# A change to a kernel

A Trainium2 kernel in Tile for eight cores. Each change is traced through the code before it is run; then its result is given, and at the end why.

## The inputs

From the reference program:

~~~python
kernel_name = 'mk_adj_resnorm_d1_adj_r2_fb7ef5'
~~~

The reference program's inputs, by name, type and shape, before any split over the cores:

~~~text
x: bfloat16 [128, 128, 384]
adj: bfloat16 [128, 128, 128]
L0_gnn_Wl: bfloat16 [2, 384, 384]
L0_gnn_bl: bfloat16 [2, 384]
L0_gnn_Ws: bfloat16 [2, 384, 384]
L0_gnn_bs: bfloat16 [2, 384]
L0_gnn_Wr: bfloat16 [2, 384, 384]
L0_gnn_br: bfloat16 [2, 384]
L0_gnn_ln_w: bfloat16 [2, 384]
L0_gnn_ln_b: bfloat16 [2, 384]
~~~

## The kernel

This version passes the check below.

~~~python
import math
import concourse.bass as bass
import concourse.tile as tile
from concourse import mybir
from concourse.kernels.custom_comms.operand import get_peer_info
from concourse.libnrt import PhysicalAddress, logical_to_physical_core_id
AF = mybir.ActivationFunctionType
ALU = mybir.AluOpType
AX = mybir.AxisListType
F32 = mybir.dt.float32
BF16 = mybir.dt.bfloat16
NB = 16
G = 4
NG = NB // G
P = 128
D = 384
C = 3
L = 2
def input_shard_spec():
    return {
        "x": (("core_a", "core_b", "hbm"), None, None),
        "adj": (("core_a", "core_b", "hbm"), None, None),
    }
ORDER = [(0, 0), (1, 0), (2, 0), (0, 1), (3, 0), (1, 1), (2, 1), (3, 1)]
NU = len(ORDER)
PIECES = [(0, 0, 4), (1, 0, 2), (1, 2, 2), (2, 0, 2), (2, 2, 2), (3, 0, 2), (3, 2, 2)]
KAPPA = 2.0 ** -16
ALPHA = KAPPA / math.sqrt(D * 1e-12)
def kernel(tc, ins, outs):
    nc = tc.nc
    x, adj = ins["x"], ins["adj"]
    out = outs[0]
    inv_t = 1.0 / math.sqrt(float(D))
    inv_sqrt_d = 1.0 / math.sqrt(float(D))
    ET = mybir.EngineType
    with (
        tc.sbuf_pool(name="const", bufs=1) as const,
        tc.sbuf_pool(name="work", bufs=2) as work,
        tc.psum_pool(name="pt", bufs=2) as pt,
        tc.psum_pool(name="pu", bufs=2) as pu,
        tc.psum_pool(name="ph", bufs=2) as ph,
        tc.psum_pool(name="pc", bufs=2) as pc,
    ):
        xs = [const.tile([P, G, D], BF16, name=f"x{g}") for g in range(NG)]
        adjs = [const.tile([P, G, P], BF16, name=f"adj{g}") for g in range(NG)]
        biasr = const.tile([P, L, 3, D], BF16, name="biasr")
        gcol_b = const.tile([P, C], BF16, name="gcol_b")
        bcol_b = const.tile([P, C], BF16, name="bcol_b")
        g2 = const.tile([P, D], BF16, name="g2")
        b2 = const.tile([P, D], BF16, name="b2")
        xg = x[:, :, :].rearrange("(b g) i d -> g i b d", g=NG)
        ag = adj[:, :, :].rearrange("(b g) i j -> g i b j", g=NG)
        W = [ins["L0_gnn_W" + t] for t in "lsr"]
        Bv = [ins["L0_gnn_b" + t] for t in "lsr"]
        wraw = {}
        def big():
            return work.tile([P, G * D], BF16, name="big", bufs=6)
        def load_w(l, t, eng):
            wraw[l, t] = big()[:, :C * D].rearrange("p (c d) -> p c d", c=C)
            eng.dma_start(out=wraw[l, t], in_=W[t][l].rearrange("(c p) d -> p c d", p=P))
        def load_bias(l):
            for t in range(3):
                nc.sync.dma_start(
                    out=biasr[:, l, t, :], in_=Bv[t][l, :].unsqueeze(0).broadcast_to([P, D])
                )
        nc.sync.dma_start(out=xs[0][:, 0:2], in_=xg[0][:, 0:2])
        nc.sync.dma_start(out=xs[0][:, 2:4], in_=xg[0][:, 2:4])
        for t in (0, 2, 1):
            load_w(0, t, nc.scalar)
        nc.sync.dma_start(out=adjs[0][:], in_=ag[0])
        load_bias(0)
        nc.sync.dma_start(out=xs[1][:], in_=xg[1])
        nc.sync.dma_start(out=adjs[1][:], in_=ag[1])
        for t in (0, 2, 1):
            load_w(1, t, nc.sync)
        load_bias(1)
        nc.sync.dma_start(out=xs[2][:], in_=xg[2])
        nc.sync.dma_start(out=adjs[2][:], in_=ag[2])
        nc.sync.dma_start(out=gcol_b[:], in_=ins["L0_gnn_ln_w"][0, :].rearrange("(c p) -> p c", p=P))
        nc.sync.dma_start(out=bcol_b[:], in_=ins["L0_gnn_ln_b"][0, :].rearrange("(c p) -> p c", p=P))
        nc.sync.dma_start(out=g2[:], in_=ins["L0_gnn_ln_w"][1, :].unsqueeze(0).broadcast_to([P, D]))
        nc.sync.dma_start(out=b2[:], in_=ins["L0_gnn_ln_b"][1, :].unsqueeze(0).broadcast_to([P, D]))
        nc.sync.dma_start(out=xs[3][:], in_=xg[3])
        nc.sync.dma_start(out=adjs[3][:], in_=ag[3])
        onesb = const.tile([P, P], BF16, name="onesb")
        nc.vector.memset(onesb[:], 1.0)
        ident = const.tile([P, P], BF16, name="ident")
        nc.gpsimd.affine_select(
            out=ident[:], in_=onesb[:], compare_op=ALU.is_equal, fill=0.0,
            base=0, pattern=[[-1, P]], channel_multiplier=1,
        )
        mhalf = const.tile([P, G], F32, name="mhalf")
        nc.vector.memset(mhalf[:], -0.5)
        onef = const.tile([P, 1], F32, name="onef")
        nc.vector.memset(onef[:], 1.0)
        notfirst = const.tile([P, 1], F32, name="notfirst")
        nc.gpsimd.affine_select(
            out=notfirst[:], in_=onef[:], compare_op=ALU.is_gt, fill=0.0,
            base=0, pattern=[[0, 1]], channel_multiplier=1,
        )
        zc = const.tile([P, 2], BF16, name="zc")
        zf = const.tile([P, 2], F32, name="zf")
        nc.vector.memset(zf[:], KAPPA * 1e-10)
        nc.vector.tensor_copy(out=zc[:, 0:1], in_=zf[:, 0:1])
        nc.vector.tensor_copy(out=zf[:, 1:2], in_=zc[:, 0:1])
        nc.vector.tensor_tensor(out=zc[:, 1:2], in0=zf[:, 0:1], in1=zf[:, 1:2], op=ALU.subtract)
        H = [const.tile([P, 2, D + 1], BF16, name=f"H{k}") for k in range(4)]
        for h in H:
            nc.vector.memset(h[:, :, D:D + 1], KAPPA)
        gcol = const.tile([P, C], F32, name="gcol")
        bcol = const.tile([P, C], F32, name="bcol")
        bsum = const.tile([P, L * 3], F32, name="bsum")
        recv = [
            const.tile([P, 7, nb, D], BF16, name=f"recv{k}") for k, (_, _, nb) in enumerate(PIECES)
        ]
        def prep_bias_act(l):
            for t in range(3):
                k = l * 3 + t
                bjunk = work.tile([P, D], BF16, name="junk")
                yield nc.scalar.activation(
                    bjunk[:], biasr[:, l, t, :], AF.Identity, scale=1.0 / D, accum_out=bsum[:, k:k + 1]
                )
        def prep_bias_dve(l):
            for t in range(3):
                k = l * 3 + t
                yield nc.vector.tensor_scalar(
                    out=biasr[:, l, t, :], in0=biasr[:, l, t, :],
                    scalar1=bsum[:, k:k + 1], scalar2=ALPHA, op0=ALU.subtract, op1=ALU.mult,
                )
            yield nc.vector.tensor_copy(out=biasr[0:1, l, 0, :], in_=biasr[0:1, l, 1, :])
        wT = [[const.tile([P, C, D], BF16, name=f"wT{l}_{t}") for t in range(3)] for l in range(L)]
        def prep_w(l, t, c):
            ps = pt.tile([P, 8 * P], BF16, name="tr")[:, :D]
            wsum = work.tile([P, 1], F32, name="wsum", bufs=4)
            wtmp = work.tile([P, D], BF16, name="wtmp", bufs=4)
            def pe():
                for ec in range(C):
                    nc.tensor.transpose(
                        ps[:, ec * P:(ec + 1) * P], wraw[l, t][:, ec, c * P:(c + 1) * P], ident[:]
                    )
            def act():
                nc.scalar.activation(wtmp[:], ps, AF.Identity, accum_out=wsum[:])
            def dve():
                nc.vector.tensor_scalar(
                    out=wsum[:], in0=wsum[:], scalar1=1.0 / D, scalar2=None, op0=ALU.mult
                )
                nc.vector.tensor_scalar(
                    out=wT[l][t][:, c, :], in0=wtmp[:], scalar1=wsum[:], scalar2=ALPHA,
                    op0=ALU.subtract, op1=ALU.mult,
                )
            return pe, act, dve
        adj3 = [const.tile([P, G, 3, P], BF16, name=f"adj3_{g}") for g in range(NG)]
        nts = {}
        class Front:
            def __init__(self, u):
                self.g, self.l = ORDER[u]
            def transposes(self):
                g, l = self.g, self.l
                src = xs[g][:] if l == 0 else nts[g]
                self.tA = pt.tile([P, 8 * P], BF16, name="tr")[:].rearrange("p (k i) -> p k i", k=8)
                for c in range(2):
                    for b in range(G):
                        nc.tensor.transpose(
                            self.tA[:, c * G + b, :], src[:, b, c * P:(c + 1) * P], ident[:]
                        )
                self.tB = pt.tile([P, 8 * P], BF16, name="tr")[:].rearrange("p (k i) -> p k i", k=8)
                for b in range(G):
                    nc.tensor.transpose(self.tB[:, b, :], src[:, b, 2 * P:3 * P], ident[:])
                if l == 0:
                    for b in range(G):
                        nc.tensor.transpose(self.tB[:, G + b, :], adjs[g][:, b, :], ident[:])
            def evacuate(self):
                g, l = self.g, self.l
                self.hT = work.tile([P, C, G, P], BF16, name="hT")
                if l == 0:
                    nc.scalar.copy(self.hT[:, 0:2].rearrange("p c b i -> p (c b) i"), self.tA)
                    nc.scalar.copy(self.hT[:, 2], self.tB[:, :G])
                    at = work.tile([P, G, P], BF16, name="adjT")
                    nc.scalar.copy(at[:], self.tB[:, G:])
                    for t, (op, cm) in enumerate(
                        [(ALU.is_gt, 1), (ALU.is_equal, 1), (ALU.is_gt, -1)]
                    ):
                        nc.gpsimd.affine_select(
                            out=adj3[g][:, :, t, :], in_=at[:], compare_op=op, fill=0.0, base=0,
                            pattern=[[0, G], [-cm, P]], channel_multiplier=cm,
                        )
                else:
                    for c in range(C):
                        ps = self.tA[:, c * G:(c + 1) * G] if c < 2 else self.tB[:, :G]
                        nc.scalar.activation(
                            self.hT[:, c], ps, AF.Relu, scale=gcol[:, c:c + 1], bias=bcol[:, c:c + 1]
                        )
            def scores(self):
                self.u = pu.tile([P, G, P], F32, name="u")
                for b in range(G):
                    for c in range(C):
                        nc.tensor.matmul(
                            self.u[:, b, :], lhsT=self.hT[:, c, b, :], rhs=self.hT[:, c, b, :],
                            start=(b == 0 and c == 0), stop=(c == C - 1), skip_group_check=True,
                        )
            def rowmax(self):
                negm = work.tile([P, G], F32, name="negm")
                nc.vector.tensor_reduce(
                    out=negm[:], in_=self.u[:], axis=AX.X, op=ALU.max, negate=True
                )
                self.dm = work.tile([P, G, P], BF16, name="dm")
                nc.vector.tensor_tensor(
                    out=self.dm[:], in0=ident[:].unsqueeze(1).broadcast_to([P, G, P]),
                    in1=negm[:].unsqueeze(2).broadcast_to([P, G, P]), op=ALU.mult,
                )
            def submax(self):
                nc.tensor.matmul(
                    self.u[:], lhsT=onesb[:], rhs=self.dm[:], start=False, stop=True,
                    skip_group_check=True,
                )
            def exp(self):
                self.et = work.tile([P, G, P], BF16, name="et")
                nc.scalar.activation(self.et[:], self.u[:], AF.Exp, scale=inv_t)
            def mask(self):
                self.dl = work.tile([P, G, 3, P], BF16, name="dl")
                nc.vector.tensor_tensor(
                    out=self.dl[:], in0=self.et[:].unsqueeze(2).broadcast_to([P, G, 3, P]),
                    in1=adj3[self.g][:], op=ALU.mult,
                )
            def diag(self):
                self.dg = pu.tile([P, G, P], F32, name="u")
                nc.tensor.matmul(
                    self.dg[:], lhsT=onesb[:], rhs=self.dl[:, :, 1, :], start=True, stop=True
                )
            def diag_sb(self):
                self.db = work.tile([P, G, P], BF16, name="db")
                nc.scalar.copy(self.db[:], self.dg[:])
            def own_state(self):
                self.hs = work.tile([P, C, G, P], BF16, name="hs")
                nc.vector.tensor_tensor(
                    out=self.hs[:], in0=self.hT[:],
                    in1=self.db[:].unsqueeze(1).broadcast_to([P, C, G, P]), op=ALU.mult,
                )
                nc.vector.tensor_copy(out=self.dl[0:1, :, 0, :], in_=self.db[0:1, :, :])
        fronts = {}
        hps, cps, sss, rr, t2s, ys, sums, sqs = {}, {}, {}, {}, {}, {}, {}, {}
        def unit(s):
            return s // G, s % G, ORDER[s // G][0], ORDER[s // G][1]
        def states(s):
            u, b, g, l = unit(s)
            f = fronts[u]
            for e, t in enumerate((0, 2)):
                hp = ph.tile([P, D], F32, name="hp")
                for c in range(C):
                    nc.tensor.matmul(
                        hp[:], lhsT=f.hT[:, c, b, :], rhs=wT[l][t][:, c, :],
                        start=(c == 0), stop=(c == C - 1),
                    )
                hps[s, e] = hp
        def states_sb(s):
            u, b, g, l = unit(s)
            h = H[s % len(H)]
            nc.vector.scalar_tensor_tensor(
                out=h[:, 0, :D], in0=hps.pop((s, 0))[:], scalar=notfirst[:], in1=biasr[:, l, 0, :],
                op0=ALU.mult, op1=ALU.add,
            )
            nc.vector.tensor_tensor(
                out=h[:, 1, :D], in0=hps.pop((s, 1))[:], in1=biasr[:, l, 2, :], op=ALU.add
            )
        def context(s):
            u, b, g, l = unit(s)
            f, h = fronts[u], H[s % len(H)]
            cp = cps[s] = pc.tile([P, D + 1], F32, name="cp")
            for c in range(C):
                nc.tensor.matmul(
                    cp[:, :D], lhsT=f.hs[:, c, b, :], rhs=wT[l][1][:, c, :],
                    start=(c == 0), stop=False, skip_group_check=True,
                )
            for e, t in enumerate((0, 2)):
                nc.tensor.matmul(
                    cp[:], lhsT=f.dl[:, b, t, :], rhs=h[:, e, :], start=False, stop=False,
                    skip_group_check=True,
                )
            for k in range(2):
                nc.tensor.matmul(
                    cp[:, D:D + 1], lhsT=f.et[:, b, :], rhs=zc[:, k:k + 1], start=False, stop=(k == 1),
                    skip_group_check=True,
                )
        def square(s):
            ss = work.tile([P, 1], F32, name="ss", bufs=4)
            junk = work.tile([P, D + 1], BF16, name="junk1")
            nc.scalar.activation(junk[:], cps[s][:], AF.Square, scale=inv_sqrt_d, accum_out=ss[:])
            r = rr[s] = work.tile([P, 1], F32, name="r", bufs=4)
            nc.gpsimd.tensor_tensor(out=r[:], in0=ss[:], in1=mhalf[:, 0:1], op=ALU.pow)
        def normed1(s):
            u, b, g, l = unit(s)
            if b == 0:
                nts[g] = big()[:].rearrange("p (b d) -> p b d", b=G)
            nc.scalar.activation(
                nts[g][:, b, :], cps.pop(s)[:, :D], AF.Identity, scale=rr.pop(s)[:]
            )
        def normed2(s):
            t0 = work.tile([P, D], BF16, name="t0")
            nc.scalar.activation(t0[:], cps.pop(s)[:, :D], AF.Identity, scale=rr.pop(s)[:])
            t1 = work.tile([P, D], BF16, name="t1")
            nc.gpsimd.tensor_tensor(out=t1[:], in0=t0[:], in1=g2[:], op=ALU.mult)
            t2 = t2s[s] = work.tile([P, D], BF16, name="t2", bufs=3)
            nc.gpsimd.tensor_tensor(out=t2[:], in0=t1[:], in1=b2[:], op=ALU.add)
        def normed2_dve(s):
            t1 = work.tile([P, D], BF16, name="t1")
            nc.vector.scalar_tensor_tensor(
                out=t1[:], in0=cps.pop(s)[:, :D], scalar=rr.pop(s)[:], in1=g2[:],
                op0=ALU.mult, op1=ALU.mult,
            )
            t2 = t2s[s] = work.tile([P, D], BF16, name="t2", bufs=3)
            nc.vector.tensor_tensor(out=t2[:], in0=t1[:], in1=b2[:], op=ALU.add)
        def residual(s):
            u, b, g, l = unit(s)
            if b == 0:
                ys[g] = big()[:].rearrange("p (b d) -> p b d", b=G)
                sums[g] = work.tile([P, G], F32, name="sums")
                sqs[g] = work.tile([P, G], F32, name="sqs")
            nc.vector.scalar_tensor_tensor(
                out=ys[g][:, b, :], in0=t2s.pop(s)[:], scalar=0.0, in1=xs[g][:, b, :],
                op0=ALU.max, op1=ALU.add, accum_out=sums[g][:, b:b + 1],
            )
        def residual_sq(s):
            u, b, g, l = unit(s)
            junk = work.tile([P, D], BF16, name="junk")
            nc.scalar.activation(
                junk[:], ys[g][:, b, :], AF.Square, scale=inv_sqrt_d, accum_out=sqs[g][:, b:b + 1]
            )
        stat = {}
        def stats(k):
            g, b0, nb = PIECES[k]
            sm, sq = sums[g][:, b0:b0 + nb], sqs[g][:, b0:b0 + nb]
            mu = work.tile([P, G], F32, name="mu")[:, :nb]
            v = work.tile([P, G], F32, name="v")[:, :nb]
            rs = work.tile([P, G], F32, name="rs")[:, :nb]
            nc.vector.scalar_tensor_tensor(
                out=v, in0=sm, scalar=-1.0 / (D * D), in1=sm, op0=ALU.mult, op1=ALU.mult
            )
            nc.vector.tensor_tensor(out=v, in0=v, in1=sq, op=ALU.add)
            nc.vector.tensor_scalar(
                out=v, in0=v, scalar1=0.0, scalar2=1e-5, op0=ALU.max, op1=ALU.add
            )
            nc.gpsimd.tensor_tensor(out=rs, in0=v, in1=mhalf[:, :nb], op=ALU.pow)
            nc.vector.tensor_scalar(out=mu, in0=sm, scalar1=1.0 / D, scalar2=None, op0=ALU.mult)
            stat[k] = mu, rs
        def result(k):
            g, b0, nb = PIECES[k]
            mu, rs = stat.pop(k)
            for j in range(nb):
                nc.vector.tensor_scalar(
                    out=xs[g][:, b0 + j, :], in0=ys[g][:, b0 + j, :],
                    scalar1=mu[:, j:j + 1], scalar2=rs[:, j:j + 1],
                    op0=ALU.subtract, op1=ALU.mult,
                )
        o_cols = out[:, :, :].rearrange("(r b g) p f -> g b p r f", r=8, g=NG)
        o_rows = out[:, :, :].rearrange("(k g) p f -> g p k f", g=NG)
        def exchange(cc, k):
            g, b0, nb = PIECES[k]
            nc.sync.dma_start(out=o_rows[g][:, b0:b0 + nb], in_=xs[g][:, b0:b0 + nb])
            for arm in tc.SwitchCoreId([ET.Pool, ET.SP], n=128):
                base = arm.logical - arm.logical % 8
                me = arm.logical % 8
                pa = [
                    PhysicalAddress.from_phys(
                        logical_to_physical_core_id(base + r, arm.node_id_4), node_id=arm.node_id_4
                    )
                    for r in range(8)
                ]
                peers = [get_peer_info(p, pa[0]) for p in pa]
                if me == 0:
                    n = sum(bin(q.peer_dma_mask).count("1") for q in peers[1:])
                    got = recv[k][:]
                    cc.wait_inc(cc.sems[k], n, acquire=[got])
                    if nb == G:
                        nc.sync.dma_start(
                            out=o_rows[g][:, G:], in_=got.rearrange("p r b f -> p (r b) f")
                        )
                    else:
                        for b in range(nb):
                            nc.sync.dma_start(out=o_cols[g][b0 + b][:, 1:], in_=got[:, :, b, :])
                else:
                    q = peers[me]
                    cc.remote_dma(
                        recv[k][:, me - 1], xs[g][:, b0:b0 + nb], remote_sem=cc.sems[k],
                        pid=q.peer_pid, routing_id=q.peer_routing_id,
                        dma_engine_mask=q.peer_dma_mask,
                    )
        NS = NU * G
        plan = {}
        def at(s, phase, fn):
            plan.setdefault((s, phase), []).append(fn)
        for u in range(1, NU):
            f = fronts[u] = Front(u)
            s0 = (u - 1) * G
            if u > 1:
                at(s0 - 1, "pe_y", f.transposes)
                at(s0, "act_front", f.evacuate)
            at(s0 + 1, "pe_x", f.scores)
            at(s0 + 1, "dve_front", f.rowmax)
            at(s0 + 2, "pe_x", f.submax)
            at(s0 + 2, "act_front", f.exp)
            at(s0 + 2, "dve_front", f.mask)
            at(s0 + 3, "pe_x", f.diag)
            at(s0 + 3, "act_front", f.diag_sb)
            at(s0 + 3, "dve_front", f.own_state)
        for s in range(NS):
            u, b, g, l = unit(s)
            at(s + 1, "act_sq", lambda s=s: square(s))
            if l == 0:
                at(s + 1, "act_n", lambda s=s: normed1(s))
            elif s < NS - 2:
                at(s + 1, "act_n", lambda s=s: normed2(s))
                at(s + 2, "dve_fin", lambda s=s: residual(s))
                at(s + 3, "act_first", lambda s=s: residual_sq(s))
            else:
                at(s + 1, "dve_fin", lambda s=s: normed2_dve(s))
                at(s + 1, "dve_fin", lambda s=s: residual(s))
                at(s + 2, "act_first", lambda s=s: residual_sq(s))
        for k, (g, b0, nb) in enumerate(PIECES):
            u = ORDER.index((g, 1))
            s = u * G + b0 + nb - 1
            d = 3 if s < NS - 2 else 2
            at(s + d, "dve_end", lambda k=k: stats(k))
            at(s + d, "dve_out", lambda k=k: result(k))
            at(s + d, "exchange", k)
        todo = [(1, t, c) for t in (0, 2, 1) for c in range(C)]
        free = [s for s in range(NS) if s % G != 3]
        for (l, t, c), s in zip(todo, free):
            box = []
            def start(l=l, t=t, c=c, box=box):
                box.extend(prep_w(l, t, c))
                box[0]()
            at(s, "pe_y", start)
            at(s + 1, "act_late", lambda box=box: box[1]())
            at(s + 2, "dve_late", lambda box=box: box[2]())
        at(3, "act_late", lambda: list(prep_bias_act(1)))
        def late_consts():
            list(prep_bias_dve(1))
            nc.vector.tensor_copy(out=gcol[:], in_=gcol_b[:])
            nc.vector.tensor_copy(out=bcol[:], in_=bcol_b[:])
        at(4, "dve_late", late_consts)
        f = fronts[0] = Front(0)
        f.transposes()
        f.evacuate()
        f.scores()
        f.rowmax()
        f.submax()
        f.exp()
        f.mask()
        f.diag()
        f.diag_sb()
        f.own_state()
        for t in (0, 2, 1):
            for c in range(C):
                for fn in prep_w(0, t, c):
                    fn()
        for i in prep_bias_act(0):
            tc.keep_in_program_order(i)
        for i in prep_bias_dve(0):
            tc.keep_in_program_order(i)
        fronts[1].transposes()
        fronts[1].evacuate()
        with tc.collective(
            replica_groups=[list(range(8))], shared_outs=[r[:] for r in recv], sems=len(PIECES)
        ) as cc, tc.manual_schedule(engines={ET.PE, ET.Activation, ET.DVE, ET.Pool}):
            states(0)
            states_sb(0)
            for s in range(NS + 8):
                def run(*phases):
                    for p in phases:
                        for fn in plan.pop((s, p), []):
                            fn()
                if s + 1 < NS:
                    states(s + 1)
                    states_sb(s + 1)
                run("act_first", "act_sq", "pe_x", "act_front", "act_n", "dve_front", "dve_fin")
                run("dve_end", "act_late", "dve_late", "dve_out")
                if s < NS:
                    context(s)
                run("pe_y")
                if s == G * 3:
                    cc.wait_entry_barrier(synchronizes=[])
                for k in plan.pop((s, "exchange"), []):
                    exchange(cc, k)
        assert not plan, plan.keys()
~~~

## The check

Each version is built for the chip and then run in the instruction-level simulator with its race detector on. The run must end, and the outputs must be finite and agree with the reference within bounds. A version can fail by a data race, a semaphore race, a deadlock, NaN or inf, wrong values, a read of memory that it has not written, or a refusal by the build. The simulator fills memory that was never written with NaN and refuses most reads of bytes that still belong to an earlier tile. Tile gives a tile its slot at its first write; tiles of one tag take their slots in the order in which the code first writes them, while other ready work may be reordered; a deadlock over slots is found when the kernel is built.

## Change 1, to the kernel above

~~~diff
--- before.py
+++ after.py
@@ -44,6 +44,7 @@
         xs = [const.tile([P, G, D], BF16, name=f"x{g}") for g in range(NG)]
         adjs = [const.tile([P, G, P], BF16, name=f"adj{g}") for g in range(NG)]
         biasr = const.tile([P, L, 3, D], BF16, name="biasr")
+        bcols = const.tile([P, 3, L, C], BF16, name="bcols")
         gcol_b = const.tile([P, C], BF16, name="gcol_b")
         bcol_b = const.tile([P, C], BF16, name="bcol_b")
         g2 = const.tile([P, D], BF16, name="g2")
@@ -68,6 +69,8 @@
         for t in (0, 2, 1):
             load_w(0, t, nc.scalar)
         nc.sync.dma_start(out=adjs[0][:], in_=ag[0])
+        for t in range(3):
+            nc.sync.dma_start(out=bcols[:, t], in_=Bv[t][:, :].rearrange("l (c p) -> p l c", p=P))
         load_bias(0)
         nc.sync.dma_start(out=xs[1][:], in_=xg[1])
         nc.sync.dma_start(out=adjs[1][:], in_=ag[1])
@@ -113,42 +116,63 @@
         recv = [
             const.tile([P, 7, nb, D], BF16, name=f"recv{k}") for k, (_, _, nb) in enumerate(PIECES)
         ]
-        def prep_bias_act(l):
-            for t in range(3):
-                k = l * 3 + t
-                bjunk = work.tile([P, D], BF16, name="junk")
-                yield nc.scalar.activation(
-                    bjunk[:], biasr[:, l, t, :], AF.Identity, scale=1.0 / D, accum_out=bsum[:, k:k + 1]
-                )
+        def bias_sums():
+            ps = pu.tile([P, G, P], F32, name="u")[:, 0, :L * 3]
+            for c in range(C):
+                nc.tensor.matmul(
+                    ps, lhsT=onesb[:], rhs=bcols[:, :, :, c].rearrange("p t l -> p (t l)"),
+                    start=(c == 0), stop=(c == C - 1), skip_group_check=True,
+                )
+            nc.vector.tensor_scalar(
+                out=bsum[:], in0=ps, scalar1=1.0 / D, scalar2=None, op0=ALU.mult
+            )
         def prep_bias_dve(l):
             for t in range(3):
-                k = l * 3 + t
+                k = t * L + l
                 yield nc.vector.tensor_scalar(
                     out=biasr[:, l, t, :], in0=biasr[:, l, t, :],
                     scalar1=bsum[:, k:k + 1], scalar2=ALPHA, op0=ALU.subtract, op1=ALU.mult,
                 )
             yield nc.vector.tensor_copy(out=biasr[0:1, l, 0, :], in_=biasr[0:1, l, 1, :])
         wT = [[const.tile([P, C, D], BF16, name=f"wT{l}_{t}") for t in range(3)] for l in range(L)]
-        def prep_w(l, t, c):
+        nmean = const.tile([P, L, 3, C], F32, name="nmean")
+        wsums = {}
+        def weight_sums(l, ts):
+            if l not in wsums:
+                wsums[l] = pu.tile([P, G, P], F32, name="u")[:, 0, :9].rearrange(
+                    "p (t c) -> p t c", t=3
+                )
+            for t in ts:
+                for c in range(C):
+                    for ec in range(C):
+                        nc.tensor.matmul(
+                            wsums[l][:, t, c:c + 1], lhsT=wraw[l, t][:, ec, c * P:(c + 1) * P],
+                            rhs=onesb[:, 0:1], start=(ec == 0), stop=(ec == C - 1),
+                            skip_group_check=True,
+                        )
+        def weight_means(l, t0, t1):
+            nc.vector.tensor_scalar(
+                out=nmean[:, l, t0:t1], in0=wsums[l][:, t0:t1], scalar1=-ALPHA / D, scalar2=None,
+                op0=ALU.mult,
+            )
+        def prep_w(l, t, c, eng):
             ps = pt.tile([P, 8 * P], BF16, name="tr")[:, :D]
-            wsum = work.tile([P, 1], F32, name="wsum", bufs=4)
-            wtmp = work.tile([P, D], BF16, name="wtmp", bufs=4)
             def pe():
                 for ec in range(C):
                     nc.tensor.transpose(
                         ps[:, ec * P:(ec + 1) * P], wraw[l, t][:, ec, c * P:(c + 1) * P], ident[:]
                     )
-            def act():
-                nc.scalar.activation(wtmp[:], ps, AF.Identity, accum_out=wsum[:])
-            def dve():
-                nc.vector.tensor_scalar(
-                    out=wsum[:], in0=wsum[:], scalar1=1.0 / D, scalar2=None, op0=ALU.mult
-                )
-                nc.vector.tensor_scalar(
-                    out=wT[l][t][:, c, :], in0=wtmp[:], scalar1=wsum[:], scalar2=ALPHA,
-                    op0=ALU.subtract, op1=ALU.mult,
-                )
-            return pe, act, dve
+            def sb():
+                if eng is nc.scalar:
+                    eng.activation(
+                        wT[l][t][:, c, :], ps, AF.Identity, scale=ALPHA, bias=nmean[:, l, t, c:c + 1]
+                    )
+                else:
+                    eng.tensor_scalar(
+                        out=wT[l][t][:, c, :], in0=ps, scalar1=ALPHA, scalar2=nmean[:, l, t, c:c + 1],
+                        op0=ALU.mult, op1=ALU.add,
+                    )
+            return pe, sb
         adj3 = [const.tile([P, G, 3, P], BF16, name=f"adj3_{g}") for g in range(NG)]
         nts = {}
         class Front:
@@ -419,20 +443,20 @@
             u = ORDER.index((g, 1))
             s = u * G + b0 + nb - 1
             d = 3 if s < NS - 2 else 2
-            at(s + d, "dve_end", lambda k=k: stats(k))
+            at(s + d, "dve_first", lambda k=k: stats(k))
             at(s + d, "dve_out", lambda k=k: result(k))
-            at(s + d, "exchange", k)
+            at(s + d + 1, "exchange", k)
         todo = [(1, t, c) for t in (0, 2, 1) for c in range(C)]
-        free = [s for s in range(NS) if s % G != 3]
+        at(0, "pe_y", lambda: weight_sums(1, (0, 1, 2)))
+        at(1, "dve_late", lambda: weight_means(1, 0, 3))
+        free = [1, 2, 2, 4, 5, 6, 8, 9, 10]
         for (l, t, c), s in zip(todo, free):
             box = []
             def start(l=l, t=t, c=c, box=box):
-                box.extend(prep_w(l, t, c))
+                box.extend(prep_w(l, t, c, nc.scalar))
                 box[0]()
             at(s, "pe_y", start)
             at(s + 1, "act_late", lambda box=box: box[1]())
-            at(s + 2, "dve_late", lambda box=box: box[2]())
-        at(3, "act_late", lambda: list(prep_bias_act(1)))
         def late_consts():
             list(prep_bias_dve(1))
             nc.vector.tensor_copy(out=gcol[:], in_=gcol_b[:])
@@ -449,12 +473,15 @@
         f.diag()
         f.diag_sb()
         f.own_state()
+        n = 0
         for t in (0, 2, 1):
+            weight_sums(0, (t,))
+            weight_means(0, t, t + 1)
             for c in range(C):
-                for fn in prep_w(0, t, c):
+                for fn in prep_w(0, t, c, nc.scalar if n % 2 else nc.vector):
                     fn()
-        for i in prep_bias_act(0):
-            tc.keep_in_program_order(i)
+                n += 1
+        bias_sums()
         for i in prep_bias_dve(0):
             tc.keep_in_program_order(i)
         fronts[1].transposes()
@@ -471,14 +498,16 @@
                             fn()
                 if s + 1 < NS:
                     states(s + 1)
+                run("act_first", "dve_first", "act_sq")
+                if s + 1 < NS:
                     states_sb(s + 1)
-                run("act_first", "act_sq", "pe_x", "act_front", "act_n", "dve_front", "dve_fin")
-                run("dve_end", "act_late", "dve_late", "dve_out")
+                for k in plan.pop((s, "exchange"), []):
+                    exchange(cc, k)
+                run("pe_x", "act_front", "act_n", "dve_front", "dve_fin")
+                run("act_late", "dve_late", "dve_out")
                 if s < NS:
                     context(s)
                 run("pe_y")
                 if s == G * 3:
                     cc.wait_entry_barrier(synchronizes=[])
-                for k in plan.pop((s, "exchange"), []):
-                    exchange(cc, k)
         assert not plan, plan.keys()
~~~

### Trace

1. Hunks in order.
 - `bcols` [P,3,L,C] bf16 is added to `const`, filled by three sync-queue DMAs.
 - `prep_bias_act` goes. `bias_sums` takes its place, using a `pu` tile of tag `u`. The index into `bsum` becomes `t * L + l`.
 - `nmean`, `wsums`, `weight_sums` and `weight_means` are new. `prep_w` loses tags `wsum` and `wtmp` and returns two functions.
 - The plan moves `stats` to `dve_first` and `exchange` one step later. Layer-1 sums go to steps 0 and 1, and `free` changes.
 - The prologue alternates DVE and ACT for `prep_w(0, ...)`.
 - The loop runs `states_sb` after `act_sq`, and `exchange` before `pe_x`.

2. `bcols` load. `Bv[t][:, :].rearrange("l (c p) -> p l c", p=P)` is [128,2,3], and `bcols[:, t]` is [128,2,3]. Partition steps sit in dim 0 on the SBUF side. The runs are single elements, slow but legal, far below the per-engine descriptor limit (128·6 = 768 in total). All three `t` are written before `bias_sums` reads them.

3. `bias_sums` values. The operand `bcols[:, :, :, c]` has strides t=6, l=3, so (t l) merges to step 3, count 6. With `onesb` as `lhsT`, each output partition holds the sum over p, and accumulating c=0,1,2 covers all 384 elements. Column t·2+l times 1/D is the mean. `prep_bias_dve` reads `k = t * L + l`, up to 2·2+1 = 5 of 6, so both layers agree. `bsum` is written before either layer's subtraction, at prologue for l=0 and at step 4 for l=1.

4. `weight_sums` values. `lhsT=wraw[l, t][:, ec, c*P:(c+1)*P]` is [e, d], and the rhs is `onesb[:, 0:1]`, so out[d] is the sum over e of that chunk. Three `ec` give the full row sum of the transposed weight. Then `nmean` = -ALPHA/D·sum, and ALPHA·w + nmean equals ALPHA·(w - mean), the old formula. Shapes are [P,3,3] to [P,3,3], or [P,1,3] for one t.

5. Do the nine groups in one bank break one another, since each sets `start=(ec == 0)`? Group (0,0) issues ec=0,1,2 and ends before (0,1) starts. A later start clears bits over the whole 2 KiB bank, but as the Trainium skill's PSUM page puts it, only bits are cleared and unwritten bytes stay readable. No group resumes after another's start, so the sums survive.

6. Layer 0 reads `wsums[0][:, t0:t1]` on DVE while PE goes on to the next t in the same bank. That is the collision hazard. This part is outside `manual_schedule`, and Tile serializes same-bank pairs of two engines within a tensor. For layer 1 all nine groups run at step 0 and `weight_means(1, 0, 3)` at step 1, after the whole write. Read-after-write on the tile orders them.

7. Slots of `u`, bufs=2. First writes run u0, dg0, wsums[0], bias sums, wsums[1], u1, dg1.
 - wsums[0] needs u0 released, which `f.exp()` does. It is held until the t=1 means.
 - The bias tile needs dg0's release, by `f.diag_sb()`.
 - wsums[1] at step 0 `pe_y` takes a slot freed in the prologue.
 - u1 at step 1 `pe_x` takes the other, freed by the prologue's reads.
 - dg1 at step 3 needs wsums[1] or u1 gone; `weight_means` reads wsums[1] at step 1 `dve_late`, and `f.exp()` reads u1 at step 2.
 Does u1 at step 1 wait on anything later in its own queue? It waits only for the bias read or the wsums[0] read, both before the loop. No cycle.

8. Slots of `tr`, bufs=2, under `free = [1, 2, 2, 4, 5, 6, 8, 9, 10]`.
 - Step 1 starts one tile, read at step 2 `act_late`.
 - Step 2 `pe_y` starts two tiles, filling both slots; both are read at step 3 `act_late`, before `fronts[2].transposes` at step 3 `pe_y`.
 - At step 4 `act_front` evacuates tA and tB, then `pe_y` starts the next.
 - Step 6 is read at 7 before `fronts[3].transposes` at 7; step 10 is read at 11 before those at 11.
 Each wait points to an earlier ACT instruction, so the double start closes.

9. Are the layer-1 weights ready? `todo` runs t=0 (steps 1,2,2), t=2 (4,5,6), t=1 (8,9,10), each written one step later. `states(12)` is issued at step 11 and needs t=0 and t=2, done by step 7. `context(12)` at step 12 needs t=1, done at step 11. `nmean[:, 1]` is written at step 1 and first read at step 2.

10. Tag `big`, six buffers. All six `wraw` tiles fill it. nts[0] is first written at step 1 and needs a layer-0 `wraw` released; those readers are in the prologue. nts[1] and nts[2], at 5 and 9, take the other layer-0 slots. ys[0] at step 14 comes after the last layer-1 transpose at step 10. No stall on itself.

11. Operands of `sb`. ACT gets a PSUM bf16 input, immediate scale and F32 `[P,1]` bias. DVE gets one PSUM tensor, an immediate and an F32 pointer scalar. PSUM reads may be of any dtype, and the output is SBUF bf16. The test `eng is nc.scalar` rests on the attribute returning one object; no printed line shows otherwise.

12. `stats` in `dve_first`. Piece 0: s=15, d=3, step 18. `residual_sq(15)` is at step 18 `act_first`, which `run("act_first", "dve_first", "act_sq")` places before. Piece (2,2,2): s=27, step 30, same pattern. Last piece: s=31, d=2, step 33; `residual_sq(31)` is at 33 `act_first`, and `residual_sq(30)` at 32. All `sqs` columns are written in time.

13. `states_sb(s + 1)` now follows `stats` on DVE. `stats` waits on ACT's `residual_sq`, which needs the previous step's `residual`. `square(s - 1)` needs the previous step's `context`. Neither needs this step's `states_sb`. `states(s + 1)` on PE needs only `states_sb(s)` for the `hp` slots. H has four buffers, so the write to H[(s+1)%4] waits on `context(s - 3)`, long issued.

14. `exchange` at s+d+1: steps 19, 27, 28 or later, ending at 33 for (3,0,2) and 34 for the last, inside NS+8 = 40. `result` wrote `xs` at s+d `dve_out`, one step before, so the DMA's read has its writer. The entry barrier at step 12 precedes step 19. The peers' sends need nothing from core 0's later work, so core 0's earlier `cc.wait_inc` closes no cycle. Each piece keeps its own semaphore and count.

15. Phase names: `dve_end` is no longer planned, and `dve_first` is run. The last `act_late` is 11, so `assert not plan` holds. In `exchange`, `n` is local and does not disturb the new outer `n`. Space: `wtmp` (4·768 bytes) goes, against a few dozen bytes added.

16. Weighing: no printed line shows a fault. The riskiest new access is the shared bank of `wsums`, read on DVE between PE groups. Sequential groups in `weight_sums` and the tile's tracked reads in `weight_means` close it. Residual doubt lies with the `is` comparison and the builder's scheduling. The forecast is a pass.

Verdict before the run: it passes the check (chance of passing: 86 in 100).

### Result

The version passed the check.

## Why change 1 passed

A near version read memory that it had not written, or went out of bounds:

~~~text
concourse.bass_interp.WorkerFailure: Worker process crashed during simulation: 1 (exit code 1), 2 (exit code 1), 3 (exit code 1), 4 (exit code 1), 5 (exit code 1), 6 (exit code 1), 7 (exit code 1), 8 (exit code 1)
Worker 1 raised RuntimeError: Attempt to read data for sbuf tensor wT1_1_198 (id: 51) accessed memory that's uninitialized
(The other workers' errors are in this exception's `raised`, and on stderr.)
~~~

From that version to this one:

~~~diff
--- before.py
+++ after.py
@@ -450,5 +450,5 @@
         at(0, "pe_y", lambda: weight_sums(1, (0, 1, 2)))
         at(1, "dve_late", lambda: weight_means(1, 0, 3))
-        free = [s for s in range(1, NS) if s % G != 3]
+        free = [1, 2, 2, 4, 5, 6, 8, 9, 10]
         for (l, t, c), s in zip(todo, free):
             box = []
~~~

The riskiest point is the deadline of the layer-1 weights. `ORDER` puts (0, 1) fourth, so `context(12)`, issued in step 12, is the first reader of `wT[1][1]`. `todo` ends with (1, 1, 0), (1, 1, 1), (1, 1, 2), which `free = [1, 2, 2, 4, 5, 6, 8, 9, 10]` starts in steps 8, 9 and 10. Each is written one step later at `act_late`, so the last lands in step 11, ahead of that read.

The near list, `range(1, NS)` without `s % G == 3`, is 1, 2, 4, 5, 6, 8, 9, 10, 12. There (1, 1, 2) starts in `pe_y` of step 12, after `context(12)`, and is written in step 13. The matmul with `rhs=wT[l][1][:, c, :]` at c = 2 therefore reads bytes not yet written. The message names `wT1_1`, the only weight late there: t=0 and t=2 are finished by step 9, before `states(12)` in step 11.

The rule comes from the code: inside `tc.manual_schedule` a weight chunk must be written before its first reader in the order in which the code issues them. For `context` the `act_late` or `dve_late` of the same step is still in time, since `context(s)` follows both. The doubled 2 buys back the slot lost when step 0 went to `weight_sums`. Both `tr` slots serve that double start, and both are read at step 3 `act_late`, before `fronts[2].transposes` in `pe_y`.

On a chip. No chip run of this version is shown, and a pass in the simulator leaves that open.

The trace in hindsight. The forecast was right, and step 9 decided it: t=1 written by step 11, `context(12)` in step 12.

Step 14 is false in "steps 19, 27, 28 or later": the exchanges fall in steps 19, 25, 27, 29, 31, 33 and 34. The closing argument, `result` one step earlier, holds for each.

Step 15 is false in "a few dozen bytes added": `bcols` is 36 and `nmean` 72 bytes per partition, 108 in all before padding, still far under the 3072 of `wtmp`.

Step 16 placed the greatest risk in the `wsums` bank; the near run shows the weight schedule was nearer to failing. The pass settles the doubts over the `is` comparison and the builder's scheduling.

To carry over. When a change moves hand-scheduled preparation by a step, recount for the last item the step that writes it and the step of its first reader. Recount the slots of its pool tag wherever two items start in one step.
